# A change to a kernel

A Trainium2 kernel in raw Bass. Each change is traced through the code before it is run; then its result is given, and at the end why.

## The inputs

From the reference program:

~~~python
kernel_name = 'mk_seq_postln_d2_jaxref_r8_9af5e7'
~~~

The reference program's inputs, by name, type and shape:

~~~text
L0_attn_x: float32 [8, 256, 128]
L0_attn_Wq: float32 [128, 128]
L0_attn_Wk: float32 [128, 128]
L0_attn_Wv: float32 [128, 128]
L0_attn_Wo: float32 [128, 128]
L0_ffn_base_W: float32 [128, 128]
L0_ffn_base_b: float32 [128]
L0_ffn_shared_A: float32 [16, 128]
L0_ffn_shared_B: float32 [128, 16]
L0_ffn_routed_A: float32 [6, 16, 128]
L0_ffn_routed_B: float32 [6, 128, 16]
L0_ffn_router_W: float32 [6, 128]
L0_ffn_router_b: float32 [6]
L1_attn_w_qkv: float32 [384, 128]
L1_attn_w_conv1: float32 [128]
L1_ffn_w_gate: float32 [352, 128]
L1_ffn_w_up: float32 [352, 128]
L1_ffn_w_down: float32 [128, 352]
~~~

## The kernel

This version passes the check below. Parts that the changes do not touch are left out, as marked.

~~~python
from contextlib import ExitStack
import concourse.bass as bass
from concourse import mybir
F32 = mybir.dt.float32
I32 = mybir.dt.int32
ALU = mybir.AluOpType
ACT = mybir.ActivationFunctionType
AX_X = mybir.AxisListType.X
P = 128
MM = 512
FP4_BLOCK = 16
FP4_TOP = 6.0
MAGIC = float(2 ** 22)
MAGIC_FLOOR = 1.25 * MAGIC
TIE_DOWN = 1.0 - 2.0 ** -22
RSQRT_BITS = float(0x5F1FFFF9)
RSQRT_K, RSQRT_M = 0.703952253, 2.38924456
LN_EPS = 1e-5
def seq_layers(nc: bass.Bass, x_in, Wq, Wk, Wv, Wo, base_W, base_b, shared_A, shared_B, routed_A, routed_B,
               router_W, router_b, w_qkv, w_conv1, w_gate, w_up, w_down, out):
    B, S, D = x_in.shape
    TB = S // P
    NT = B * TB
    HEADS = 16
    HD = D // HEADS
    E, R, _ = routed_A.shape
    ER = E * R
    INNER = w_gate.shape[0]
# ... lines 29 to 31 left out
    HALF_B, HALF_T = B // 2, NT // 2
    HALVES = 2
    QT = MM // D
    NQ = NT // QT
    UNITS = B
    assert D == P and TB == 2 and NT == 16 and E * R == 96 and QT == 4
    with ExitStack() as ctx:
        def sb(name, shape, dt=F32):
            return ctx.enter_context(nc.sbuf_tensor(name, shape, dt))
# ... lines 41 to 44 left out
        ident = sb("ident", [P, P])
# ... lines 46 to 60 left out
        x0 = sb("x0", [P, NT, D]); x1 = sb("x1", [P, NT, D]); x2 = sb("x2", [P, NT, D]); x3 = sb("x3", [P, NT, D])
        x0T = sb("x0T", [P, NT, P]); x1T = sb("x1T", [P, NT, P]); x2T = sb("x2T", [P, NT, P])
# ... lines 63 to 66 left out
        ss = sb("ss", [P, 4, NT]); var = sb("var", [P, 4, NT])
        rs = sb("rs", [P, 4, NT]); rs_a = sb("rs_a", [P, NT]); rs_b = sb("rs_b", [P, NT])
        lg = sb("lg", [P, NT, E]); lmax = sb("lmax", [P, NT]); le = sb("le", [P, NT, E]); ld_ = sb("ldiff", [P, NT, E])
        beat = sb("beat", [P, NT, E, E - 1]); rank = sb("rank", [P, NT, E]); top = sb("top", [P, NT, E])
        lsum = sb("lsum", [P, NT]); tsum = sb("tsum", [P, NT]); den = sb("den", [P, NT]); rden = sb("rden", [P, NT])
        gatew = sb("gatew", [P, NT, E]); hw = sb("hw", [P, NT, ER]); hwT = sb("hwT", [ER + 1, NT, P])
        agent = sb("agent", [P, NT]); agx = sb("agx", [P, HALVES, HALF_B]); krow = sb("krow", [HALF_B, HALVES, D]); kmax = sb("kmax", [HALF_B, HALVES])
# ... lines 74 to 80 stand in the diff
        w_am = sb("w_am", [P, nbw + nbd]); w_s = sb("w_s", [P, nbw + nbd]); w_r = sb("w_r", [P, nbw + nbd])
        w_n = sb("w_n", [P, 6 * D + INNER]); w_R = sb("w_R", [P, 6 * D + INNER]); w_t = sb("w_t", [P, 6 * D + INNER])
        w_q = w_t
        GX = QT * D
        x_am = sb("x_am", [P, NT * NB_X]); x_s = sb("x_s", [P, NT * NB_X]); x_r = sb("x_r", [P, NT * NB_X])
        x_n = x0T[:, :, :].rearrange("p t d -> p (t d)")
        x_R = x2T[:, :, :].rearrange("p t d -> p (t d)"); x_t = sb("x_t", [P, GX]); x_q = sb("x_q", [P, NT * D])
        xqT = sb("xqT", [P, NT, P])
        HN = TB * INNER
        NBU = TB * NB_H
        sil = sb("sil", [P, 2, HN]); h = sb("h", [P, 2, HN])
        h_am = sb("h_am", [P, 2, NBU]); h_s = sb("h_s", [P, 2, NBU]); h_r = sb("h_r", [P, 2, NBU])
# ... lines 93 to 95 left out
        chain_bank = (bank[4], bank[7])
        LN_STEP = {(2, 2): 1, (2, 3): 1, (3, 0): 2, (3, 1): 3, (3, 2): 4}
        names = ("rs ld_x0 ld_x1 ld_attn ld_gate ld_down ld_ffn ld_rb ld_agent ident_z ident cent mask pads ones "
# ... lines 99 to 105 stand in the diff
        s = {n: sem("s_" + n) for n in names}
        block = ctx.enter_context(nc.Block())
        def tok(ap):
            return ap.rearrange("b (p j) d -> p b j d", j=TB)
        @block.sync
        def _(sp):
            for k in range(HALVES):
                b0 = k * HALF_B
                sp.dma_start(x0[:, k * HALF_T:(k + 1) * HALF_T, :].rearrange("p (b j) d -> p b j d", j=TB),
# ... lines 115 to 123 left out
            for g in range(NQ):
# ... lines 125 to 127 left out
            sp.wait_ge(s["stored"], 16 * NQ)
        @block.gpsimd
        def _(pool):
            pool.memset(ident[:, :], 0.0).then_inc(s["ident_z"], 1)
            pool.wait_ge(s["ident_z"], 1)
            pool.affine_select(out=ident[:, :], in_=ident[:, :], compare_op=ALU.not_equal, fill=1.0, base=0,
                               pattern=[[-1, P]], channel_multiplier=1).then_inc(s["ident"], 1)
            pool.wait_ge(s["ident"], 1)
            pool.tensor_scalar(cent[:, :], ident[:, :], 1.0, -1.0 / D, ALU.mult, ALU.add).then_inc(s["cent"], 1)
# ... lines 137 to 151 left out
            def fp4_value(q, scale, dst, done):
                pool.tensor_tensor(blocks(dst), blocks(q), scale.unsqueeze(2).to_broadcast([P, scale.shape[1], FP4_BLOCK]),
                                   ALU.mult).then_inc(s[done], 1)
# ... lines 155 to 160 left out
            before = [("wd_q", 1)]
            def input_value(g):
                n = QT * NB_X
                pool.wait_ge(s["x_c"], g + 1)
                pool.wait_ge(s[before[0][0]], before[0][1])
                fp4_value(x_n[:, g * GX:(g + 1) * GX], x_s[:, g * n:(g + 1) * n], x_q[:, g * GX:(g + 1) * GX], "x_q")
                before[0] = ("x_q", g + 1)
            def hidden_value(u):
                i = u % 2
                pool.wait_ge(s["h_c"], u + 1)
                pool.wait_ge(s[before[0][0]], before[0][1])
# ... lines 172 to 183 left out
        def _(pe):
# ... lines 185 to 190 left out
            def attn_weights():
                pe.wait_ge(s["ident"], 1)
# ... lines 193 to 204 left out
            def x0_transposes(q):
                if q == 0:
                    pe.wait_ge(s["ident"], 1)
# ... lines 208 to 221 left out
            def ffn_weights():
                pe.wait_ge(s["ld_ffn"], 16 * 7)
                pe.wait_ge(s["x0T_sb"], 4)
                pe.matmul(bank[2][0:R, 0:D], wsb[:, :], cent[:, :], start=True, stop=True)
                pe.transpose(bank[2][:, D:D + ER + E], wra[:, :], ident[0:ER + E, 0:ER + E])
# ... lines 227 to 232 stand in the diff
                pe.wait_ge(s["attn"], k + 1)
                for i in range(HALF_B):
                    m = pe.matmul(cols(bank[k], i), attn[:, k * HALF_B + i, :], wv[:, :], start=True, stop=True)
                m.then_inc(s["avT_ps"], 1)
            def attn_map(k):
                pe.wait_ge(s["avT_sb"], k + 1)
                for i in range(HALF_B):
                    m = pe.matmul(cols(bank[4 + k], i), av_T[:, k * HALF_B + i, :], woC[:, :], start=True, stop=True)
                m.then_inc(s["mix_ps"], 1)
            def attn_out(k):
# ... lines 243 to 246 left out
                for q in (2 * k, 2 * k + 1):
                    for i in range(QT):
                        t = q * QT + i
                        m = pe.matmul(cols(bank[2 + 4 * k + q % 2], i), x0T[:, t, :], mix[:, t // TB, :], start=True, stop=True)
# ... lines 251 to 257 stand in the diff
                        pe.wait_ge(s["x1T_sb"], q - 1)
                    transposes(bank[q % 2], x1, q).then_inc(s["x1T_ps"], 1)
            def experts_in(k):
                for q in (2 * k, 2 * k + 1):
                    pe.wait_ge(s["x1T_sb"], q + 1)
                    for i in range(QT):
                        m = pe.matmul(cols(bank[2 + 4 * k + q % 2], i, ER + E), x1T[:, q * QT + i, :], wraT[:, :], start=True, stop=True)
                    m.then_inc(s["hr_ps"], 1)
            def hw_transposes(k):
                if k == 0:
                    pe.wait_ge(s["x1T_sb"], 4)
                else:
                    pe.wait_ge(s["hwT_sb"], 2)
                for q in (2 * k, 2 * k + 1):
                    pe.wait_ge(s["hw"], q + 1)
                    for i in range(QT):
                        m = pe.transpose(bank[q % 2][0:ER, i * P:(i + 1) * P], hw[:, q * QT + i, :], ident[:, :])
                    m.then_inc(s["hwT_ps"], 1)
            def ffn_out(k):
                pe.wait_ge(s["ones"], 1)
                pe.wait_ge(s["hw"], 2 * k + 2)
                for q in (2 * k, 2 * k + 1):
                    for i in range(QT):
# ... lines 281 to 283 left out
                        if i == 0:
                            pe.wait_ge(s["hwT_sb"], q + 1)
                        m = pe.matmul(y, hwT[:, t, :], wrbC[:, :], start=False, stop=True)
                    m.then_inc(s["y2_ps"], 1)
            def agent_weights():
# ... lines 289 to 291 left out
                pe.transpose(bank[5][:, D:2 * D], wqkv[:, 1, :], ident[:, :])
                pe.matmul(bank[5][:, 2 * D:3 * D], wqkv[:, 2, :], cent[:, :], start=True, stop=True).then_inc(s["w3_ps"], 1)
            def gate_up_weights():
                pe.wait_ge(s["wgu_q"], 1)
                pe.wait_ge(s["w3_sb"], 1)
                for c in range(6):
                    n = CH[c % 3]
                    m = pe.transpose(bank[4 + c // 3][:, (c % 3) * P:(c % 3) * P + n], w_q[0:n, c * D:(c + 1) * D], ident[0:n, 0:n])
# ... lines 300 to 305 left out
                                  start=True, stop=True)
                m.then_inc(s["wd_ps"], 1)
            def of(k):
# ... lines 309 to 315 stand in the diff
                    b = t // TB % HALF_B
                    m = pe.matmul(chain_bank[k][:, b:b + 1], x2[:, t, :], agent[:, t:t + 1], start=(t % TB == 0), stop=(t % TB == TB - 1))
                m.then_inc(s["agx_ps"], 1)
# ... lines 319 to 321 left out
            def key_column(k):
                pe.wait_ge(s["kprob"], k + 1)
                pe.transpose(chain_bank[k][:, 0:HALF_B], kprob[:, k, :], ident[0:HALF_B, 0:HALF_B]).then_inc(s["kT_ps"], 1)
# ... lines 325 to 329 left out
            def score_rows(k):
                pe.wait_ge(s["sc"], k + 1)
                for j in range(TB):
                    m = pe.transpose(chain_bank[k][0:HALF_B, j * P:(j + 1) * P], sc[:, k, j:HALF_T:TB], ident[:, :])
                m.then_inc(s["srow_ps"], 1)
            def score_columns(k):
                pe.wait_ge(s["sprob"], k + 1)
                for j in range(TB):
                    m = pe.transpose(chain_bank[k][:, j * HALF_B:(j + 1) * HALF_B], sprob[:, k, j, :], ident[0:HALF_B, 0:HALF_B])
                m.then_inc(s["sT_ps"], 1)
            def token_sums(k):
                pe.wait_ge(s["sT"], k + 1)
                for t in of(k):
                    b = t // TB % HALF_B
                    m = pe.matmul(chain_bank[k][:, b:b + 1], x2[:, t, :], sT[:, k, t % TB, b:b + 1], start=(t % TB == 0), stop=(t % TB == TB - 1))
                m.then_inc(s["ux_ps"], 1)
            def values(k):
                pe.wait_ge(s["ux"], k + 1)
# ... lines 348 to 350 left out
            def input_transposes(g):
                pe.wait_ge(s["x_q"], g + 1)
                if g == 0:
                    pe.wait_ge(s["y3"], 2)
# ... lines 355 to 368 left out
            def hidden_transposes(u):
# ... lines 370 to 372 left out
                for j in range(TB):
                    for c in range(3):
                        o = j * INNER + c * P
                        m = pe.transpose(bank[6 - j][0:CH[c], c * P:(c + 1) * P], h_q[:, u % 2, o:o + CH[c]], ident[:, :])
                    m.then_inc(s["hqT_ps"], 1)
            def down(u):
                if u:
                    pe.wait_ge(s["y4"], u)
                else:
                    pe.wait_ge(s["y3"], 4)
# ... lines 383 to 393 left out
            scores(0)
            x0_transposes(2)
            x0_transposes(3)
# ... lines 397 to 405 stand in the diff
            gate_up_weights()
            x1_transposes(0)
            experts_in(0)
# ... lines 409 to 445 left out
        def _(act):
# ... lines 447 to 455 left out
            def copy(o, i, done):
                act.activation(o, i, ACT.Copy).then_inc(s[done], 1)
# ... lines 458 to 468 left out
            def heads_exp(k):
                act.wait_ge(s["zd"], k + 1)
                b0 = k * HALF_B
                act.activation(zc[:, b0:b0 + HALF_B, :], zc[:, b0:b0 + HALF_B, :], ACT.Exp,
                               scale=float(HD) ** -0.5).then_inc(s["ze"], 1)
# ... lines 474 to 489 stand in the diff
            def groups(k):
                return (2 * k, 2 * k + 1)
            def x1T_copy(q):
                act.wait_ge(s["x1T_ps"], q + 1)
                copy(flat(x1T, q * QT, QT), bank[q % 2], "x1T_sb")
            def router_exp(k):
                act.wait_ge(s["lg"], k + 1)
                t0 = k * HALF_T
                act.activation(le[:, t0:t0 + HALF_T, :], ld_[:, t0:t0 + HALF_T, :], ACT.Exp).then_inc(s["lge"], 1)
            def hwT_copy(q):
                act.wait_ge(s["hwT_ps"], q + 1)
                copy(hwT[0:ER, q * QT:(q + 1) * QT, :].rearrange("p t d -> p (t d)"), bank[q % 2][0:ER, :], "hwT_sb")
            def small(k, ready, o, i, done):
                act.wait_ge(s[ready], k + 1)
                copy(o, i, done)
            def agx_copy(k):
                small(k, "agx_ps", agx[:, k, :], chain_bank[k][:, 0:HALF_B], "agx")
            def key_exp(k):
                act.wait_ge(s["krow_m"], k + 1)
                act.activation(krow[:, k, :], chain_bank[k][0:HALF_B, 0:D], ACT.Exp, bias=kmax[:, k:k + 1], scale=float(D) ** -0.5,
                               accum_out=ksum[:, k:k + 1]).then_inc(s["krow_e"], 1)
            def kT_copy(k):
                small(k, "kT_ps", kT[:, k, :], chain_bank[k][:, 0:HALF_B], "kT")
            def score_exp(k):
                act.wait_ge(s["srow_m"], k + 1)
                act.activation(srow[:, k, :], chain_bank[k][0:HALF_B, 0:TB * P], ACT.Exp, bias=smax[:, k:k + 1],
                               accum_out=ssum[:, k:k + 1]).then_inc(s["srow_e"], 1)
            def sT_copy(k):
# ... lines 518 to 526 stand in the diff
                for i in range(QT):
                    t = q * QT + i
                    m = act.activation(x[:, t, :], y[:, t, :], ACT.Copy, scale=rs[:, layer, t:t + 1])
                m.then_inc(s[done], 1)
            def input_abs(g):
                act.wait_ge(s["x_n"], g + 1)
                act.activation(x_R[:, g * GX:(g + 1) * GX], x_n[:, g * GX:(g + 1) * GX], ACT.Abs, scale=MAGIC).then_inc(s["x_R"], 1)
            def input_T(g):
                act.wait_ge(s["xqT_ps"], g + 1)
                copy(flat(xqT, g * QT, QT), bank[4], "xqT_sb")
# ... lines 537 to 542 left out
            def h_abs(u):
                act.wait_ge(s["h_n"], u + 1)
                act.activation(h_R[:, u % 2, :], h_n[:, u % 2, :], ACT.Abs, scale=MAGIC).then_inc(s["h_R"], 1)
            def h_T(u):
                if u >= 2:
                    act.wait_ge(s["y4_ps"], u - 1)
                for j in range(TB):
                    act.wait_ge(s["hqT_ps"], TB * u + j + 1)
                    act.activation(hqT[:, u % 2, j, 0:2, :].rearrange("p c d -> p (c d)"), bank[6 - j][:, 0:2 * P], ACT.Copy)
                    copy(hqT[0:CH[2], u % 2, j, 2, :], bank[6 - j][0:CH[2], 2 * P:3 * P], "hqT_sb")
            def y4_squares(u):
                act.wait_ge(s["y4"], u + 1)
                if u >= QT:
                    act.wait_ge(s["ss4"], u - QT + 1)
                elif u == 0:
                    act.wait_ge(s["ss3"], NQ)
                for j in range(TB):
# ... lines 560 to 565 stand in the diff
            act.wait_ge(s["w1_ps"], 1)
            act.activation(wqT[:, :], bank[7][:, 0:D], ACT.Copy)
            act.activation(wkT[:, :], bank[7][:, D:2 * D], ACT.Copy)
            copy(woC[:, :], bank[7][:, 2 * D:3 * D], "w1_sb")
            gram_copy(1)
            gq_copy(0)
# ... lines 572 to 614 stand in the diff
            key_exp(1)
# ... lines 616 to 636 stand in the diff
                if k in (3, 5):
# ... lines 638 to 647 stand in the diff
                if k in (1, 3):
                    input_abs(k // 2 + 2)
                if k == 6:
                    normalise(3, 0)
                if k == 8:
                    normalise(3, 1)
                if k == 9:
                    normalise(3, 2)
        @block.vector
        def _(dve):
            steps = [0]
            def link(ins):
                steps[0] += 1
                ins.then_inc(s["dve_step"], 1)
                dve.wait_ge(s["dve_step"], steps[0])
            def mark(ins):
                steps[0] += 1
                ins.then_inc(s["dve_step"], 1)
                return steps[0]
            def after(step):
                dve.wait_ge(s["dve_step"], step)
# ... lines 669 to 672 left out
            def fp4_scale(src, amax, scale, inv):
                link(dve.tensor_reduce(amax, blocks(src), AX_X, ALU.max, apply_absolute_value=True))
                link(dve.tensor_scalar(scale, amax, 1.0 / FP4_TOP, 1e-12, ALU.mult, ALU.max))
                link(dve.reciprocal(inv, scale))
            def fp4_norm(src, inv, dst, done):
                dve.scalar_tensor_tensor(out=blocks(dst), in0=blocks(src), scalar=TIE_DOWN, in1=each(inv),
                                         op0=ALU.mult, op1=ALU.mult).then_inc(s[done], 1)
            def fp4_sum(a, n, t):
                link(dve.scalar_tensor_tensor(out=t, in0=a, scalar=MAGIC_FLOOR, in1=n, op0=ALU.max, op1=ALU.add))
            def fp4_code(a, t, q, done):
# ... lines 683 to 700 stand in the diff
                return b[:, :].rearrange("p (t d) -> p t d", d=D)
            def normalise(layer, q, src, dst, done):
                dve.tensor_tensor(dst[:, q * QT:(q + 1) * QT, :], src, over_features(rs[:, layer, q * QT:(q + 1) * QT]),
                                  ALU.mult).then_inc(s[done], 1)
            def q_bank(q):
                return bank[2 + 4 * (q // 2) + q % 2]
            WN = 6 * D
            wgu_f = wgu[:, :, :].rearrange("p c d -> p (c d)")
            def gate_up_first():
# ... lines 710 to 712 left out
                fp4_norm(wgu_f, w_r[:, 0:nbw], w_n[:, 0:WN], "wgu_n")
            def gate_up_sum():
                dve.wait_ge(s["wgu_R"], 1)
                fp4_sum(w_R[:, 0:WN], w_n[:, 0:WN], w_t[:, 0:WN])
            def gate_up_code():
                fp4_code(w_R[:, 0:WN], w_t[:, 0:WN], w_n[:, 0:WN], "wgu_c")
            def down_first():
                dve.wait_ge(s["ld_down"], 16)
                fp4_scale(wdn[:, :], w_am[:, nbw:], w_s[:, nbw:], w_r[:, nbw:])
                fp4_norm(wdn[:, :], w_r[:, nbw:], w_n[:, WN:], "wd_n")
            def down_second():
                dve.wait_ge(s["wd_R"], 1)
                fp4_sum(w_R[:, WN:], w_n[:, WN:], w_t[:, WN:])
                fp4_code(w_R[:, WN:], w_t[:, WN:], w_n[:, WN:], "wd_c")
            def heads(k):
                b0 = k * HALF_B
                zs = zm[:, b0:b0 + HALF_B, :]
                zck = zc[:, b0:b0 + HALF_B, :]
                dve.wait_ge(s["z_ps"], k + 1)
                if k == 0:
                    dve.wait_ge(s["mask"], 3)
                mk = head_mask[:, :].unsqueeze(1).to_broadcast([P, HALF_B, D])
                dve.tensor_tensor(zs, tiles(bank[6 + k]), mk, ALU.mult).then_inc(s["z_read"], 1)
                dve.wait_ge(s["z_read"], k + 1)
                link(dve.tensor_reduce(zck, zs.rearrange("p b (h i) -> p b i h", i=HD), AX_X, ALU.add))
                link(dve.tensor_reduce(zmax[:, b0:b0 + HALF_B], zck, AX_X, ALU.max))
                dve.tensor_tensor(zck, zck, zmax[:, b0:b0 + HALF_B].unsqueeze(2).to_broadcast([P, HALF_B, HD]),
                                  ALU.subtract).then_inc(s["zd"], 1)
            def heads_end(k):
                b0 = k * HALF_B
                zck = zc[:, b0:b0 + HALF_B, :]
                dve.wait_ge(s["ze"], k + 1)
                link(dve.tensor_reduce(zsum[:, b0:b0 + HALF_B], zck, AX_X, ALU.add))
                link(dve.reciprocal(zrec[:, b0:b0 + HALF_B], zsum[:, b0:b0 + HALF_B]))
                link(dve.tensor_tensor(zck, zck, zrec[:, b0:b0 + HALF_B].unsqueeze(2).to_broadcast([P, HALF_B, HD]), ALU.mult))
                dve.tensor_tensor(attn[:, b0:b0 + HALF_B, :].rearrange("p b (h i) -> p b h i", i=HD),
                                  zck.unsqueeze(2).to_broadcast([P, HALF_B, HEADS, HD]),
                                  head_mask[:, :].rearrange("p (h i) -> p h i", i=HD).unsqueeze(1).to_broadcast([P, HALF_B, HEADS, HD]),
                                  ALU.mult).then_inc(s["attn"], 1)
            def attn_map(k):
                b0 = k * HALF_B
                dve.wait_ge(s["mix_ps"], k + 1)
# ... lines 755 to 772 stand in the diff
                dve.wait_ge(s["ld_rb"], 16)
                def hr(q, lo, n):
                    return q_bank(q)[:, 0:QT * (ER + E)].rearrange("p (t w) -> p t w", w=ER + E)[:, :, lo:lo + n]
                for q in (2 * k, 2 * k + 1):
                    dve.wait_ge(s["hr_ps"], q + 1)
                    link(dve.tensor_tensor(lg[:, q * QT:(q + 1) * QT, :], hr(q, ER, E),
                                           rbias[:, :].unsqueeze(1).to_broadcast([P, QT, E]), ALU.add))
                link(dve.tensor_reduce(lmax[:, t0:t0 + HALF_T], L, AX_X, ALU.max))
                dve.tensor_tensor(ld_[:, t0:t0 + HALF_T, :], L, lmax[:, t0:t0 + HALF_T].unsqueeze(2).to_broadcast([P, HALF_T, E]),
                                  ALU.subtract).then_inc(s["lg"], 1)
                for e in range(E):
                    if e:
                        m = dve.tensor_tensor(beat[:, t0:t0 + HALF_T, e, 0:e], L[:, :, 0:e], L[:, :, e:e + 1].to_broadcast([P, HALF_T, e]), ALU.is_ge)
                    if e < E - 1:
                        m = dve.tensor_tensor(beat[:, t0:t0 + HALF_T, e, e:E - 1], L[:, :, e + 1:E], L[:, :, e:e + 1].to_broadcast([P, HALF_T, E - 1 - e]), ALU.is_gt)
                link(m)
                link(dve.tensor_reduce(rank[:, t0:t0 + HALF_T, :], beat[:, t0:t0 + HALF_T, :, :], AX_X, ALU.add))
                dve.wait_ge(s["lge"], k + 1)
                ek, tk = le[:, t0:t0 + HALF_T, :], top[:, t0:t0 + HALF_T, :]
                dve.tensor_reduce(lsum[:, t0:t0 + HALF_T], ek, AX_X, ALU.add)
                link(dve.scalar_tensor_tensor(out=tk, in0=rank[:, t0:t0 + HALF_T, :], scalar=1.5, in1=ek, op0=ALU.is_lt, op1=ALU.mult))
                link(dve.tensor_reduce(tsum[:, t0:t0 + HALF_T], tk, AX_X, ALU.add))
                link(dve.scalar_tensor_tensor(out=den[:, t0:t0 + HALF_T], in0=lsum[:, t0:t0 + HALF_T], scalar=1e-6,
                                              in1=tsum[:, t0:t0 + HALF_T], op0=ALU.mult, op1=ALU.add))
                link(dve.reciprocal(rden[:, t0:t0 + HALF_T], den[:, t0:t0 + HALF_T]))
                link(dve.tensor_tensor(gatew[:, t0:t0 + HALF_T, :], tk, rden[:, t0:t0 + HALF_T].unsqueeze(2).to_broadcast([P, HALF_T, E]), ALU.mult))
                for q in (2 * k, 2 * k + 1):
                    for i in range(QT):
                        t = q * QT + i
                        m = dve.tensor_tensor(hw[:, t, :].rearrange("p (e r) -> p e r", r=R),
# ... lines 803 to 810 stand in the diff
                for q in (2 * k, 2 * k + 1):
                    dve.wait_ge(s["ss2"], q + 1)
# ... lines 813 to 818 stand in the diff
                    m = dot(tiles(chain_bank[k])[:, i // TB, :], x2[:, t, :], prod[:, t, :], sc[:, k, i:i + 1])
                m.then_inc(s["sc"], 1)
            def key_max(k):
                dve.wait_ge(s["krow_ps"], k + 1)
                link(dve.tensor_reduce(kmax[:, k:k + 1], chain_bank[k][0:HALF_B, 0:D], AX_X, ALU.max))
                dve.tensor_scalar(kmax[:, k:k + 1], kmax[:, k:k + 1], -float(D) ** -0.5, None, ALU.mult).then_inc(s["krow_m"], 1)
            def key_prob(k):
                dve.wait_ge(s["krow_e"], k + 1)
                link(dve.reciprocal(krec[:, k:k + 1], ksum[:, k:k + 1]))
                dve.tensor_scalar(kprob[:, k, :], krow[:, k, :], krec[:, k:k + 1], None, ALU.mult).then_inc(s["kprob"], 1)
# ... lines 829 to 831 left out
            def score_prob(k):
                dve.wait_ge(s["srow_e"], k + 1)
                link(dve.reciprocal(srec[:, k:k + 1], ssum[:, k:k + 1]))
                dve.tensor_scalar(sprob[:, k, :, :].rearrange("b j p -> b (j p)"), srow[:, k, :], srec[:, k:k + 1], None, ALU.mult).then_inc(s["sprob"], 1)
            def agent_out(k):
                dve.wait_ge(s["vb_ps"], k + 1)
                for q in (2 * k, 2 * k + 1):
                    b0 = 2 * (q % 2)
                    dve.tensor_tensor(y3[:, q * QT:(q + 1) * QT, :].rearrange("p (b j) d -> p b j d", j=TB),
                                      tiles(chain_bank[k])[:, b0:b0 + 2, :].unsqueeze(2).to_broadcast([P, 2, TB, D]),
                                      x2[:, q * QT:(q + 1) * QT, :].rearrange("p (b j) d -> p b j d", j=TB),
                                      ALU.add).then_inc(s["y3"], 1)
            def xf(t, g):
                return t[:, g * GX:(g + 1) * GX]
            def input_first(g):
                src = x3[:, g * QT:(g + 1) * QT, :].rearrange("p t d -> p (t d)")
                n = QT * NB_X
                dve.wait_ge(s["x3"], g + 1)
                fp4_scale(src, x_am[:, g * n:(g + 1) * n], x_s[:, g * n:(g + 1) * n], x_r[:, g * n:(g + 1) * n])
                fp4_norm(src, x_r[:, g * n:(g + 1) * n], xf(x_n, g), "x_n")
            def input_second(g):
                n = QT * NB_X
                dve.wait_ge(s["x_R"], g + 1)
                if g:
                    dve.wait_ge(s["x_c"], g)
                fp4_sum(xf(x_R, g), xf(x_n, g), x_t[:, :])
                fp4_code(xf(x_R, g), x_t[:, :], xf(x_n, g), "x_c")
            def hidden_mult(u):
                i = u % 2
                dve.wait_ge(s["sil"], u + 1)
                dve.tensor_tensor(h[:, i, :].rearrange("p (j n) -> p j n", j=TB), sil[:, i, :].rearrange("p (j n) -> p j n", j=TB),
                                  psum[:, 1:2 * TB:2, 0:INNER], ALU.mult).then_inc(s["h"], 1)
            def hidden_max(u):
# ... lines 865 to 877 stand in the diff
                dve.wait_ge(s["h_R"], u + 1)
                if u:
                    dve.wait_ge(s["h_c"], u)
                return mark(dve.scalar_tensor_tensor(out=h_t[:, :], in0=h_R[:, i, :], scalar=MAGIC_FLOOR, in1=h_n[:, i, :], op0=ALU.max, op1=ALU.add))
            def hidden_code(u, sums):
                i = u % 2
                after(sums)
                fp4_code(h_R[:, i, :], h_t[:, :], h_n[:, i, :], "h_c")
            def result(u):
                dve.wait_ge(s["y4_ps"], u + 1)
                dve.tensor_tensor(y4[:, u * TB:(u + 1) * TB, :], tiles(bank[7])[:, 0:TB, :], x3[:, u * TB:(u + 1) * TB, :],
                                  ALU.add).then_inc(s["y4"], 1)
# ... lines 890 to 919 stand in the diff
            score_prob(0)
# ... lines 921 to 959 stand in the diff
            normalise(3, 3, y4[:, 3 * QT:, :], x4, "x4")
_INS = ['L0_attn_x', 'L0_attn_Wq', 'L0_attn_Wk', 'L0_attn_Wv', 'L0_attn_Wo', 'L0_ffn_base_W', 'L0_ffn_base_b',
        'L0_ffn_shared_A', 'L0_ffn_shared_B', 'L0_ffn_routed_A', 'L0_ffn_routed_B', 'L0_ffn_router_W',
# ... lines 963 to 979 left out
~~~

## The check

Each version is built for the chip and then run in the instruction-level simulator with its race detector on. The run must end, and the outputs must be finite and agree with the reference within bounds. A version can fail by a data race, a semaphore race, a deadlock, NaN or inf, wrong values, a read of memory that it has not written, or a refusal by the build. The simulator fills memory that was never written with NaN and refuses most reads of bytes that still belong to an earlier tile.

## Change 1, to the kernel above

~~~diff
--- before.py
+++ after.py
@@ -74,7 +74,7 @@
         ksum = sb("ksum", [HALF_B, HALVES]); krec = sb("krec", [HALF_B, HALVES]); kprob = sb("kprob", [HALF_B, HALVES, D]); kT = sb("kT", [P, HALVES, HALF_B])
         sc = sb("sc", [P, HALVES, HALF_T]); srow = sb("srow", [HALF_B, HALVES, TB * P]); smax = sb("smax", [HALF_B, HALVES])
         ssum = sb("ssum", [HALF_B, HALVES]); srec = sb("srec", [HALF_B, HALVES]); sprob = sb("sprob", [HALF_B, HALVES, TB, P]); sT = sb("sT", [P, HALVES, TB, HALF_B])
-        ux = sb("ux", [P, HALVES, HALF_B]); araw = sb("araw", [P, NT])
+        ux = sb("ux", [P, HALVES, HALF_B]); araw = sb("araw", [P, NT]); warm = sb("warm", [P, 1])
         prod = x2T
         y3 = x1
         nbw, nbd = 6 * NB_X, NB_H
@@ -99,7 +99,7 @@
                  "dve_step act_step "
                  "w1_ps w1_sb w2_ps w2a_sb w2b_ps w2_sb w3_ps w3_sb wgu_n wgu_R wgu_c wgu_q wgu_ps wgu_sb wd_n wd_R wd_c wd_q wd_ps wd_sb "
                  "gram_ps gram_sb x0T_ps x0T_sb gq_ps gq_sb z_ps z_read zd ze attn avT_ps avT_sb mix_ps mix "
-                 "y1_ps ss1 x1 x1T_ps x1T_sb hr_ps lg lge hw hwT_ps hwT_sb y2_ps ss2 x2 x2T_ps x2T_sb "
+                 "y1_ps ss1 rs12 x1 x1_act x1T_ps x1T_sb hr_ps lg lge hw hwT_ps hwT_sb y2_ps ss2 x2 x2_act warm "
                  "agent_ps agent agx_ps agx krow_ps krow_m krow_e kprob kT_ps kT vq_ps vq sc_ps sc srow_ps srow_m srow_e sprob "
                  "sT_ps sT ux_ps ux vrow_ps vrow vb_ps y3 ss3 x3 "
                  "x_n x_R x_c x_q xqT_ps xqT_sb gu_ps sil h h_n h_R h_c h_q hqT_ps hqT_sb y4_ps y4 ss4 x4 stored").split()
@@ -227,6 +227,7 @@
                 pe.matmul(bank[2][0:ER + 1, 2 * D:3 * D], wrb[:, :], cent[:, :], start=True, stop=True).then_inc(s["w2_ps"], 1)
                 pe.matmul(bank[3][:, 0:D], ident[:, :], cent[:, :], start=True, stop=False)
                 pe.matmul(bank[3][:, 0:D], wbase[:, :], cent[:, :], start=False, stop=False)
+            def ffn_weights_end():
                 pe.wait_ge(s["w2a_sb"], 1)
                 pe.matmul(bank[3][:, 0:D], wsa[:, :], wsbC[:, :], start=False, stop=True).then_inc(s["w2b_ps"], 1)
             def attn_values(k):
@@ -251,7 +252,7 @@
                     m.then_inc(s["y1_ps"], 1)
             def x1_transposes(k):
                 for q in (2 * k, 2 * k + 1):
-                    pe.wait_ge(s["x1"], q + 1)
+                    pe.wait_ge(s["x1_act" if q % 2 else "x1"], q // 2 + 1)
                     if k == 0:
                         pe.wait_ge(s["avT_sb"], 2)
                     else:
@@ -309,7 +310,8 @@
                 return range(k * HALF_T, (k + 1) * HALF_T)
             def agent_sums(k):
                 pe.wait_ge(s["agent"], k + 1)
-                pe.wait_ge(s["x2"], 2 * k + 2)
+                pe.wait_ge(s["x2"], k + 1)
+                pe.wait_ge(s["x2_act"], k + 1)
                 if k == 0:
                     pe.wait_ge(s["wgu_sb"], 2)
                 for t in of(k):
@@ -397,9 +399,11 @@
             gram_q(1)
             scores(1)
             ffn_weights()
-            for k in range(HALVES):
-                attn_values(k)
-                attn_map(k)
+            attn_values(0)
+            ffn_weights_end()
+            attn_map(0)
+            attn_values(1)
+            attn_map(1)
             attn_out(0)
             attn_out(1)
             agent_weights()
@@ -474,16 +478,25 @@
             def avT_copy(k):
                 act.wait_ge(s["avT_ps"], k + 1)
                 copy(flat(av_T, k * HALF_B, HALF_B), bank[k], "avT_sb")
-            def squares(layer, q, y_of, ready, done, before=None):
+            def squares(layer, q, y_of, ready, done, free=None):
                 act.wait_ge(s[ready], q + 1)
-                if q >= 2:
-                    act.wait_ge(s[done], q - 1)
-                elif before:
-                    act.wait_ge(s[before], NQ - 1 + q)
+                if free:
+                    act.wait_ge(s[free[0]], free[1])
                 for i in range(QT):
                     t = q * QT + i
                     m = act.activation(junk[:, q % 2 * QT + i, :], y_of(t), ACT.Square, accum_out=ss[:, layer, t:t + 1])
                 m.then_inc(s[done], 1)
+            def first_squares(q):
+                squares(0, q, y_tile, "y1_ps", "ss1", (None, None, ("ss1", 1), ("ss1", 2))[q])
+            def second_squares(q):
+                squares(1, q, y_tile, "y2_ps", "ss2", (("ss1", 3), ("ss1", 4), ("ss2", 1), ("ss2", 2))[q])
+            def third_squares(q):
+                squares(2, q, lambda t: y3[:, t, :], "y3", "ss3", (("ss2", 3), ("ss2", 4), ("ss3", 1), ("ss3", 2))[q])
+            def odd_rows(layer, k):
+                act.wait_ge(s["rs12"], 2 * layer + k + 1)
+                for t in range((2 * k + 1) * QT, (2 * k + 2) * QT):
+                    m = act.activation((x1, x2)[layer][:, t, :], y_tile(t), ACT.Copy, scale=rs[:, layer, t:t + 1])
+                m.then_inc(s[("x1_act", "x2_act")[layer]], 1)
             def y_tile(t):
                 q = t // QT
                 return bank[2 + 4 * (q // 2) + q % 2][:, (t % QT) * D:(t % QT + 1) * D]
@@ -518,9 +531,6 @@
                 small(k, "sT_ps", sT[:, k, :, :].rearrange("p j b -> p (j b)"), chain_bank[k][:, 0:TB * HALF_B], "sT")
             def ux_copy(k):
                 small(k, "ux_ps", ux[:, k, :], chain_bank[k][:, 0:HALF_B], "ux")
-            def y3_squares(k):
-                for q in groups(k):
-                    squares(2, q, lambda t: y3[:, t, :], "y3", "ss3", "ss2")
             def normalise(layer, q):
                 y, x, done = {2: (y3, x3, "x3"), 3: (y4, x4, "x4")}[layer]
                 act.wait_ge(s["rs"], LN_STEP[layer, q])
@@ -560,6 +570,8 @@
                     t = u * TB + j
                     m = act.activation(junk[:, t % (2 * QT), :], y4[:, t, :], ACT.Square, accum_out=ss[:, 3, t:t + 1])
                 m.then_inc(s["ss4"], 1)
+            act.wait_ge(s["ident"], 1)
+            act.activation(warm[:, :], ident[:, 0:1], ACT.Exp)
             gram_copy(0)
             x0T_copy(0)
             x0T_copy(1)
@@ -572,43 +584,50 @@
             x0T_copy(2)
             x0T_copy(3)
             gq_copy(1)
+            heads_exp(0)
             act.wait_ge(s["wgu_n"], 1)
             act.activation(w_R[:, 0:6 * D], w_n[:, 0:6 * D], ACT.Abs, scale=MAGIC).then_inc(s["wgu_R"], 1)
-            heads_exp(0)
             act.wait_ge(s["w2_ps"], 1)
             copy(wsbC[:, :], bank[2][0:R, 0:D], "w2a_sb")
             act.activation(wraT[:, :], bank[2][:, D:D + ER + E], ACT.Copy)
             act.activation(wrbC[:, :], bank[2][0:ER + 1, 2 * D:3 * D], ACT.Copy)
+            avT_copy(0)
             heads_exp(1)
             act.wait_ge(s["w2b_ps"], 1)
             copy(weff[:, :], bank[3][:, 0:D], "w2_sb")
-            avT_copy(0)
             avT_copy(1)
             for q in range(NQ):
-                squares(0, q, y_tile, "y1_ps", "ss1")
+                first_squares(q)
+                if q == 2:
+                    odd_rows(0, 0)
             act.wait_ge(s["w3_ps"], 1)
             act.activation(wagent[:, :], bank[5][:, 0:D], ACT.Copy)
             act.activation(wk2T[:, :], bank[5][:, D:2 * D], ACT.Copy)
             copy(wv2C[:, :], bank[5][:, 2 * D:3 * D], "w3_sb")
-            act.wait_ge(s["wd_n"], 1)
-            act.activation(w_R[:, 6 * D:], w_n[:, 6 * D:], ACT.Abs, scale=MAGIC).then_inc(s["wd_R"], 1)
+            x1T_copy(0)
+            x1T_copy(1)
+            odd_rows(0, 1)
             act.wait_ge(s["wgu_ps"], 1)
             for i in range(2):
                 copy(wguT[:, i, :], bank[4 + i][:, 0:INNER], "wgu_sb")
-            for q in range(NQ):
-                x1T_copy(q)
+            x1T_copy(2)
+            x1T_copy(3)
+            act.wait_ge(s["wd_n"], 1)
+            act.activation(w_R[:, 6 * D:], w_n[:, 6 * D:], ACT.Abs, scale=MAGIC).then_inc(s["wd_R"], 1)
             router_exp(0)
             hwT_copy(0)
             hwT_copy(1)
             router_exp(1)
-            for q in groups(0):
-                squares(1, q, y_tile, "y2_ps", "ss2", "ss1")
+            second_squares(0)
+            second_squares(1)
             hwT_copy(2)
             hwT_copy(3)
-            for q in groups(1):
-                squares(1, q, y_tile, "y2_ps", "ss2", "ss1")
+            odd_rows(1, 0)
+            second_squares(2)
+            second_squares(3)
             agx_copy(0)
             key_exp(0)
+            odd_rows(1, 1)
             kT_copy(0)
             agx_copy(1)
             score_exp(0)
@@ -616,21 +635,21 @@
             sT_copy(0)
             ux_copy(0)
             kT_copy(1)
+            third_squares(0)
+            third_squares(1)
             act.wait_ge(s["wd_ps"], 1)
             act.activation(wdC[:, 0:2, :].rearrange("p c d -> p (c d)"), bank[5][:, 0:2 * D], ACT.Copy)
             copy(wdC[0:CH[2], 2, :], bank[5][0:CH[2], 2 * D:3 * D], "wd_sb")
-            for q in groups(0):
-                squares(2, q, lambda t: y3[:, t, :], "y3", "ss3", "ss2")
+            input_abs(0)
             score_exp(1)
             sT_copy(1)
-            input_abs(0)
+            input_T(0)
             ux_copy(1)
-            input_T(0)
             input_abs(1)
             silu(0)
             input_T(1)
-            for q in groups(1):
-                squares(2, q, lambda t: y3[:, t, :], "y3", "ss3", "ss2")
+            third_squares(2)
+            third_squares(3)
             for k in range(UNITS + 3):
                 if 2 <= k < UNITS + 2:
                     h_T(k - 2)
@@ -638,10 +657,11 @@
                     input_T((k + 1) // 2)
                 if k + 1 < UNITS:
                     silu(k + 1)
+                if k == 1:
+                    normalise(2, 2)
                 if k < UNITS:
                     h_abs(k)
-                if k == 0:
-                    normalise(2, 2)
+                if k == 1:
                     normalise(2, 3)
                 if k >= 3:
                     y4_squares(k - 3)
@@ -683,18 +703,25 @@
                 dve.scalar_tensor_tensor(out=q, in0=a, scalar=MAGIC_FLOOR, in1=t, op0=ALU.max, op1=ALU.subtract).then_inc(s[done], 1)
             def fp4_value(q, scale, dst, done):
                 dve.tensor_tensor(blocks(dst), blocks(q), each(scale), ALU.mult).then_inc(s[done], 1)
+            def rsqrt_step(i, layer, t0, n):
+                v, y, a, b = var[:, layer, t0:t0 + n], rs[:, layer, t0:t0 + n], rs_a[:, t0:t0 + n], rs_b[:, t0:t0 + n]
+                if i == 0:
+                    return dve.tensor_scalar(v, ss[:, layer, t0:t0 + n], 1.0 / D, LN_EPS, ALU.mult, ALU.add)
+                if i == 1:
+                    return dve.tensor_scalar(y.bitcast(I32), v.bitcast(I32), -0.5, RSQRT_BITS, ALU.mult, ALU.add)
+                k, m = ((-RSQRT_K, RSQRT_K * RSQRT_M), (-0.5, 1.5))[(i - 2) // 3]
+                if i in (2, 5):
+                    return dve.scalar_tensor_tensor(out=a, in0=y, scalar=k, in1=y, op0=ALU.mult, op1=ALU.mult)
+                if i in (3, 6):
+                    return dve.tensor_tensor(b, a, v, ALU.mult)
+                return dve.scalar_tensor_tensor(out=y, in0=b, scalar=m, in1=y, op0=ALU.add, op1=ALU.mult)
             def rsqrt(layer, t0, n, done=None):
-                v, y, a, b = var[:, layer, t0:t0 + n], rs[:, layer, t0:t0 + n], rs_a[:, t0:t0 + n], rs_b[:, t0:t0 + n]
-                link(dve.tensor_scalar(v, ss[:, layer, t0:t0 + n], 1.0 / D, LN_EPS, ALU.mult, ALU.add))
-                link(dve.tensor_scalar(y.bitcast(I32), v.bitcast(I32), -0.5, RSQRT_BITS, ALU.mult, ALU.add))
-                for last, k, m in ((False, -RSQRT_K, RSQRT_K * RSQRT_M), (True, -0.5, 1.5)):
-                    link(dve.scalar_tensor_tensor(out=a, in0=y, scalar=k, in1=y, op0=ALU.mult, op1=ALU.mult))
-                    link(dve.tensor_tensor(b, a, v, ALU.mult))
-                    step = dve.scalar_tensor_tensor(out=y, in0=b, scalar=m, in1=y, op0=ALU.add, op1=ALU.mult)
-                    if last and done:
-                        step.then_inc(s[done], 1)
-                    else:
-                        link(step)
+                for i in range(7):
+                    link(rsqrt_step(i, layer, t0, n))
+                if done:
+                    rsqrt_step(7, layer, t0, n).then_inc(s[done], 1)
+                else:
+                    link(rsqrt_step(7, layer, t0, n))
             def over_features(ap):
                 return ap.unsqueeze(2).to_broadcast([P, ap.shape[1], D])
             def tiles(b):
@@ -755,18 +782,18 @@
                 dve.wait_ge(s["cent"], 1)
                 dve.tensor_tensor(mix[:, b0:b0 + HALF_B, :], tiles(bank[4 + k]),
                                   cent[:, :].unsqueeze(1).to_broadcast([P, HALF_B, D]), ALU.add).then_inc(s["mix"], 1)
-            def norm_spread(layer, k, squares):
-                dve.wait_ge(s[squares], 2 * k + 2)
-                rsqrt(layer, k * HALF_T, HALF_T)
+            def dot(a, b, out, sum_):
+                return dve.scalar_tensor_tensor(out=out, in0=a, scalar=1.0, in1=b, op0=ALU.mult, op1=ALU.mult, accum_out=sum_)
+            def norm_spread(layer, k):
+                dve.wait_ge(s[("ss1", "ss2")[layer]], 2 * k + 2)
+                rsqrt(layer, k * HALF_T, HALF_T, "rs12")
+                dve.wait_ge(s["rs12"], 2 * layer + k + 1)
                 if layer == 1:
                     half = slice(k * HALF_T, (k + 1) * HALF_T)
                     dve.tensor_tensor(agent[:, half], araw[:, half], rs[:, 1, half], ALU.mult).then_inc(s["agent"], 1)
-            def norm_rows(layer, k, src, dst, done):
-                for q in (2 * k, 2 * k + 1):
-                    normalise(layer, q, src(q), dst, done)
-            def norm(layer, k, src, dst, squares, done):
-                norm_spread(layer, k, squares)
-                norm_rows(layer, k, src, dst, done)
+            def even_rows(layer, k):
+                q = 2 * k
+                normalise(layer, q, tiles(q_bank(q)), (x1, x2)[layer], ("x1", "x2")[layer])
             def router(k):
                 t0 = k * HALF_T
                 L = lg[:, t0:t0 + HALF_T, :]
@@ -803,8 +830,6 @@
                                               hr(q, 0, ER)[:, i, :].rearrange("p (e r) -> p e r", r=R),
                                               gatew[:, t, :].unsqueeze(2).to_broadcast([P, E, R]), ALU.mult)
                     m.then_inc(s["hw"], 1)
-            def dot(a, b, out, sum_):
-                return dve.scalar_tensor_tensor(out=out, in0=a, scalar=1.0, in1=b, op0=ALU.mult, op1=ALU.mult, accum_out=sum_)
             def agent_dots(k):
                 if k == 0:
                     dve.wait_ge(s["w3_sb"], 1)
@@ -813,6 +838,7 @@
                     for t in range(q * QT, (q + 1) * QT):
                         dot(tiles(q_bank(q))[:, t % QT, :], wagent[:, :], prod[:, t, :], araw[:, t:t + 1])
             def token_scores(k):
+                dve.wait_ge(s["x2_act"], k + 1)
                 dve.wait_ge(s["vq_ps"], k + 1)
                 for t in range(k * HALF_T, (k + 1) * HALF_T):
                     i = t % HALF_T
@@ -865,13 +891,19 @@
                 i = u % 2
                 dve.wait_ge(s["h"], u + 1)
                 return mark(dve.tensor_reduce(h_am[:, i, :], blocks(h[:, i, :]), AX_X, ALU.max, apply_absolute_value=True))
-            def hidden_norm(u, maxima):
+            def hidden_scale(u, maxima):
                 i = u % 2
-                after(maxima)
                 if u >= 2:
                     dve.wait_ge(s["h_q"], u - 1)
-                link(dve.tensor_scalar(h_s[:, i, :], h_am[:, i, :], 1.0 / FP4_TOP, 1e-12, ALU.mult, ALU.max))
-                link(dve.reciprocal(h_r[:, i, :], h_s[:, i, :]))
+                after(maxima)
+                return mark(dve.tensor_scalar(h_s[:, i, :], h_am[:, i, :], 1.0 / FP4_TOP, 1e-12, ALU.mult, ALU.max))
+            def hidden_inverse(u, scales):
+                i = u % 2
+                after(scales)
+                return mark(dve.reciprocal(h_r[:, i, :], h_s[:, i, :]))
+            def hidden_norm(u, inverses):
+                i = u % 2
+                after(inverses)
                 fp4_norm(h[:, i, :], h_r[:, i, :], h_n[:, i, :], "h_n")
             def hidden_sum(u):
                 i = u % 2
@@ -890,30 +922,43 @@
             def spread(layer, squares, q0, n, done="rs"):
                 dve.wait_ge(s[squares], (q0 + n) * (2 if layer == 3 else 1))
                 rsqrt(layer, q0 * QT, n * QT, done)
+            chain_at = [0]
+            def spread_step(i, layer, t0, n, squares, count):
+                if i == 0:
+                    dve.wait_ge(s[squares], count)
+                else:
+                    after(chain_at[0])
+                if i < 7:
+                    chain_at[0] = mark(rsqrt_step(i, layer, t0, n))
+                else:
+                    rsqrt_step(i, layer, t0, n).then_inc(s["rs"], 1)
             def norm_input(q):
                 spread(2, "ss3", q, 1, None)
                 normalise(2, q, y3[:, q * QT:(q + 1) * QT, :], x3, "x3")
             gate_up_first()
             heads(0)
+            heads_end(0)
+            heads(1)
             gate_up_sum()
-            heads(1)
-            heads_end(0)
             heads_end(1)
             gate_up_code()
             attn_map(0)
+            down_first()
             attn_map(1)
-            down_first()
-            norm(0, 0, lambda q: tiles(q_bank(q)), x1, "ss1", "x1")
-            norm(0, 1, lambda q: tiles(q_bank(q)), x1, "ss1", "x1")
+            norm_spread(0, 0)
+            even_rows(0, 0)
+            norm_spread(0, 1)
+            even_rows(0, 1)
             router(0)
             router(1)
             agent_dots(0)
-            norm(1, 0, lambda q: tiles(q_bank(q)), x2, "ss2", "x2")
+            norm_spread(1, 0)
+            even_rows(1, 0)
             agent_dots(1)
             key_max(0)
-            norm_spread(1, 1, "ss2")
+            norm_spread(1, 1)
             key_prob(0)
-            norm_rows(1, 1, lambda q: tiles(q_bank(q)), x2, "x2")
+            even_rows(1, 1)
             token_scores(0)
             score_max(0)
             key_max(1)
@@ -921,39 +966,54 @@
             key_prob(1)
             down_second()
             agent_out(0)
+            norm_input(0)
+            input_first(0)
             token_scores(1)
-            norm_input(0)
+            input_second(0)
+            norm_input(1)
             score_max(1)
-            input_first(0)
+            input_first(1)
             score_prob(1)
-            norm_input(1)
-            input_second(0)
-            input_first(1)
             input_second(1)
             agent_out(1)
             for k in range(UNITS + 3):
+                chain = {0: None, 1: (2, 2 * QT, 2 * QT, "ss3", 4), 5: (3, 0, QT, "ss4", 2), 7: (3, QT, QT, "ss4", 4)}.get(k)
                 if k < UNITS:
                     hidden_mult(k)
+                if chain:
+                    spread_step(0, *chain)
                 if 1 <= k <= UNITS:
                     sums = hidden_sum(k - 1)
+                if chain:
+                    spread_step(1, *chain)
                 if k < UNITS:
                     maxima = hidden_max(k)
+                if chain:
+                    spread_step(2, *chain)
                 if 1 <= k <= UNITS:
                     hidden_code(k - 1, sums)
+                if chain:
+                    spread_step(3, *chain)
                 if k < UNITS:
-                    hidden_norm(k, maxima)
+                    scales = hidden_scale(k, maxima)
+                if chain:
+                    spread_step(4, *chain)
+                if k < UNITS:
+                    inverses = hidden_inverse(k, scales)
+                if chain:
+                    spread_step(5, *chain)
+                if k < UNITS:
+                    hidden_norm(k, inverses)
+                if k >= 3:
+                    result(k - 3)
+                if chain:
+                    spread_step(6, *chain)
                 if k in (2, 4):
                     input_second(k // 2 + 1)
+                if chain:
+                    spread_step(7, *chain)
                 if k in (1, 3):
                     input_first(k // 2 + 2)
-                if k >= 3:
-                    result(k - 3)
-                if k == 0:
-                    spread(2, "ss3", 2, 2)
-                if k == 5:
-                    spread(3, "ss4", 0, 1)
-                if k == 7:
-                    spread(3, "ss4", 1, 1)
                 if k == 9:
                     spread(3, "ss4", 2, 1)
             spread(3, "ss4", 3, 1, None)
~~~

### Trace

1. Hunks in order.
 - `warm` [P,1] is added. Semaphores `rs12`, `x1_act`, `x2_act`, `warm` are added and `x2T_ps`, `x2T_sb` removed.
 - PE: the last bank 3 matmul moves into `ffn_weights_end`. `x1_transposes` waits by parity; `agent_sums` waits on two counters. Attention calls are interleaved.
 - ACT: `squares` takes an explicit free count for `junk`. `odd_rows` evacuates banks 3 and 7. A warm Exp is added and the main order changes.
 - DVE: `rsqrt` is cut into 8 steps, `norm` becomes `norm_spread` plus `even_rows`, hidden scaling is split in three, rsqrt chains are interleaved, and the order changes.

2. Warm Exp: `act.wait_ge(s["ident"], 1)` precedes the read of `ident[:, 0:1]`, which `affine_select(...).then_inc(s["ident"], 1)` completes. Nothing reads `warm`. `warm` itself holds 4 bytes per partition.

3. Does splitting the bank 3 group spoil its sum? Between `ident`/`wbase` (stop=False) and the `wsa` matmul (start=False) PE runs only `attn_values(0)`, into bank 0. The Trainium skill's PSUM page says the start flag clears bits only in its own 2 KiB bank, so bank 3 keeps its partial sum.

4. Attention cycle.
 - ACT `heads_exp(0)` needs `zd` 1 from DVE `heads(0)`, and DVE `heads_end(0)` needs `ze` 1.
 - PE `attn_values(0)` needs `attn` 1. ACT gives `w2a_sb`, then `avT_copy(0)` waits `avT_ps` 1, which PE issues before `ffn_weights_end`.
 - DVE `heads(1)` gives `zd` 2; `gate_up_sum` needs `wgu_R`, issued by ACT before `avT_copy(0)`; `heads_end(1)` needs `heads_exp(1)`, after `avT_copy(0)`. All are reachable.
 - Then `w2b_ps`, `weff` copy, `avT_copy(1)`. PE reaches `attn_out` only after `attn_map(1)` waits `avT_sb` 2, behind the `weff` read of bank 3 on ACT's strict FIFO queue.

5. `junk` slots: q0 and q1 of layer 0 are free; q2 waits `ss1` 1, q3 `ss1` 2; layer 1 waits `ss1` 3, 4, `ss2` 1, 2; layer 2 waits `ss2` 3, 4, `ss3` 1, 2. Each count is the previous user of that half. `y4_squares(0)` still waits `ss3` NQ.

6. `rs12` counts: `norm_spread` order (0,0), (0,1), (1,0), (1,1) gives 1, 2, 3, 4, matching `2 * layer + k + 1`. ACT does squares 0, 1, 2, then `odd_rows(0, 0)`. DVE needs only `ss1` 2 for that. `norm_spread(0, 1)` needs `ss1` 4, from `first_squares(3)`, which follows. No cycle.

7. Banks in layer 0: DVE `even_rows(0,0)` reads bank 2, ACT `odd_rows(0,0)` reads bank 3; for k=1 banks 6 and 7. Can PE overwrite bank 3 early? `experts_in(0)` q=1 waits `x1T_sb` 2, behind the transposes that wait `x1_act` 1. Bank 2 is likewise behind `x1` 1. The parity expression gives x1≥1, x1_act≥1, x1≥2, x1_act≥2, matching one increment per half.

8. ACT then waits `w3_ps` and gives `w3_sb`; PE `gate_up_weights` and `x1_transposes(0)` follow, so `x1T_copy(0)` and `(1)` proceed, then `odd_rows(0,1)` (rs12 2), `wgu_ps`, and copies 2 and 3. `wd_n` was produced by `down_first` earlier.

9. Layer 1: `odd_rows(1,0)` stands after `hwT_copy(3)`. If PE ran `agent_sums(0)` before `hw_transposes(1)` this would stick, since `x2_act` 1 would wait for `hwT_ps` 4. The PE main order (lines 409 to 445) is left out. `odd_rows(1,1)` stands after `key_exp(0)`: the old DVE already put `key_max(0)` and `key_prob(0)` before the second half of x2, so `agent_sums(1)` already had to come after the first key row.

10. Is chain bank 7 rewritten while bank 7 still holds y2? `agent_sums(1)` writes bank 7 and waits `x2_act` 2, after ACT's last read of it; `agent` 2 covers `agent_dots(1)`. DVE reads ACT-written x2 in `token_scores` behind `dve.wait_ge(s["x2_act"], k + 1)`. `agent_out` follows that on the same queue.

11. Middle order.
 - DVE `norm_input(0)` now precedes `token_scores(1)` and needs `ss3` 1; ACT `third_squares(0)` stands after `kT_copy(1)`, which needs `key_prob(1)`, already done. `y3` 1 comes from `agent_out(0)`.
 - `input_second(0)` needs `x_R` 1; ACT `input_abs(0)` follows the `wd_ps` copy and precedes `score_exp(1)`. `down_second` precedes `agent_out(0)`, so `wd_q` is obtainable.
 - `score_max(1)` and `score_prob(1)` follow, feeding ACT `score_exp(1)` and `sT_copy(1)`.
 - `x_R` group 0 is x2T tiles 0 to 3, whereas `token_scores(1)` writes `prod` tiles 8 to 15, so the alias does not clash.

12. `input_T(0)` now precedes `ux_copy(1)`. If PE runs `values(1)`, which waits `ux` 2, before `input_transposes(0)`, then ACT waits `xqT_ps` 1 and PE waits `ux` 2 for ever. If the transposes stand before `values(1)`, both proceed: they need only `x_q` 1, given by Pool's `input_value(0)` after `input_second(0)`, and `y3` 2, given by `agent_out(0)`. The deciding lines are left out; the printed lines show no cycle by themselves.

13. rsqrt steps: i=0 variance, 1 seed, 2 to 4 with the first constants, 5 to 7 with (-0.5, 1.5), `(i - 2) // 3` giving 0, 0, 0, 1, 1, 1. This is the old sequence. In the chain each step after step 0 waits `after(chain_at[0])`, the mark of the step before. Steps are counted on one engine, so intervening marks only raise the count later.

14. Loop at k=1: DVE `hidden_mult(1)` needs `sil` 2 (ACT k=0), step 0 needs `ss3` 4 (before the ACT loop), and `hidden_norm(1)` comes before step 7, which raises `rs` to 1. ACT after `silu(2)` waits `rs` 1, writes x3 group 2, then `h_abs(1)`. DVE `input_first(2)` waits `x3` 3. No cycle.

15. At k=5 step 0 waits `ss4` 2, from `y4_squares(1)` in ACT k=4, fed by `result(1)` in DVE k=4. At k=7 `ss4` 4 comes from ACT k=6. At k=9 `ss4` 6 comes from ACT k=8. `rs` reaches 2, 3, 4, matching `LN_STEP`. At k=4 `result(1)` now precedes `input_second(3)`; `down(1)` needs the `hqT` copied by ACT at k=3 and `y4` 1 from k=3. Its place relative to `input_transposes(3)` is unseen.

16. Hidden split: `hidden_scale` marks after `maxima`, `hidden_inverse` waits its mark, and `hidden_norm` waits the inverse. The `h_q` wait still guards `h_s` before it is rewritten.

17. Weighing: the counters, banks and aliases close in the printed lines. The remaining exposure is PE order at steps 9, 12 and 15, where a wrong order would deadlock. The riskiest new access is ACT's read of bank 7 against `agent_sums(1)`, closed by `pe.wait_ge(s["x2_act"], k + 1)`. The forecast is a pass, with deadlock as the alternative.

Verdict before the run: it passes the check (chance of passing: 75 in 100).

### Result

The version passed the check.

## Why change 1 passed

A near version deadlocked:

~~~text
DeadlockException: Deadlock detected!
simulate(): machine quiescent with 62 timeline(s) still parked — deadlock:
  core 0 I-1339: parked on SemWait { wait: SyncWait { sync_type: semaphore, id: 199, ant_name: Some("s_x_R"), wait_mode: sem_ge_imm, wait_value: Some(1), wait_reg: None }, receive_overhead_ns: 7 }
  core 0 I-438: parked on SemWait { wait: SyncWait { sync_type: semaphore, id: 187, ant_name: Some("s_sprob"), wait_mode: sem_ge_imm, wait_value: Some(2), wait_reg: None }, receive_overhead_ns: 29 }
[cut]
~~~

From that version to this one:

~~~diff
--- before.py
+++ after.py
@@ -641,6 +641,6 @@
             act.activation(wdC[:, 0:2, :].rearrange("p c d -> p (c d)"), bank[5][:, 0:2 * D], ACT.Copy)
             copy(wdC[0:CH[2], 2, :], bank[5][0:CH[2], 2 * D:3 * D], "wd_sb")
+            input_abs(0)
             score_exp(1)
-            input_abs(0)
             sT_copy(1)
             input_T(0)
~~~

The tightest place is the second score softmax against the first input quantisation. The changed DVE order is `input_second(0)`, `norm_input(1)`, `score_max(1)`. `input_second(0)` waits with `dve.wait_ge(s["x_R"], g + 1)`, so at 1, and in the printed lines only ACT's `input_abs` raises `x_R`, `input_abs(0)` first. ACT's `score_exp(1)` waits `srow_m` 2, which by the code's naming `score_max(1)` supplies; its body is left out.

In this version ACT runs `input_abs(0)` before `score_exp(1)`. It needs only `x_n` 1 from `input_first(0)`, which DVE issues before `input_second(0)`. So `x_R` rises, DVE goes on to `score_max(1)`, and ACT can run `score_exp(1)`.

The near version had those two ACT calls swapped. ACT then waits for `srow_m` while DVE waits for `x_R`: a cycle. The message shows the wait on `s_x_R` for 1 (I-1339, likely DVE). I-438 waits on `s_sprob` for 2, likely PE in `score_columns(1)`, starved because `score_prob(1)` also stands behind DVE's wait. ACT's own parked wait is not in the printed part of the message.

The deciding rule comes from the code: each engine meets its waits in program order, so two in-order streams must not each place the other's producer behind their own wait.

The trace in hindsight. The forecast was right. Step 11 decided it: it noted that `input_abs(0)` "precedes `score_exp(1)`" and that `score_max(1)` follows `input_second(0)`, which are the two orders the near version set against each other. It did not spell out the cycle that a swap would make.

Steps 9, 12 and 15 rested partly on the PE order that is left out; the completed run settles those three deadlock doubts for the simulator. On a chip they are not run.

To carry over. When work on one in-order engine is moved ahead of a step that feeds another engine, check that the other engine issues the newly awaited producer before its own wait on that step; here `input_abs(0)` had to precede `score_exp(1)`.
